# A change to a kernel

A Trainium2 kernel in Tile for eight cores. Each change is traced through the code before it is run; then its result is given, and at the end why.

## The inputs

From the reference program:

~~~python
kernel_name = 'mk_adj_preln_d2_adj_r2_c40eba'
_drawn_inputs = setup_float32
def setup_float32(seed: int=0):
    np.random.seed(seed)
    _w = jnp.asarray
    def _rec_inputs():
        import jax
        import jax.numpy as jnp
        _gk = jax.random.key(0)
        x = -0.0002037 + 1 * jax.random.normal(jax.random.fold_in(_gk, 1), (5000, 128), jnp.float32)
        _a = jax.random.bernoulli(jax.random.fold_in(_gk, 2), 0.0032, (5000, 5000))
        _af = _a.astype(jnp.float32)
        adj = _af
        return (x, adj)
    x, adj = _rec_inputs()
    def _L0_gnn_setup():
        import jax, jax.numpy as jnp
        import numpy as np
        N = 5000
        F = 128
        C = 16
        AL = 0.1
        EPS = 1e-12
        key = jax.random.key(0)
        k1, k2, k3, k4 = jax.random.split(key, 4)
        A = (jax.random.uniform(k1, (N, N)) > 0.99).astype(jnp.float32)
        x = jax.random.normal(k2, (N, F), dtype=jnp.float32)
        h0 = jax.random.normal(k3, (N, F), dtype=jnp.float32)
        labels = jax.random.randint(k4, (N,), 0, C)
        y = jax.nn.one_hot(labels, C, dtype=jnp.float32)
        return {'input': x, 'A': A, 'h0': h0, 'y': y}
    _L0_gnn_all = _L0_gnn_setup()
    _L0_gnn_in = {k: v for k, v in _L0_gnn_all.items() if k in ('h0', 'y')}
    del _L0_gnn_all
    def _L1_gnn_setup():
        import jax, jax.numpy as jnp
        import numpy as np
        N = 4096
        D = 128
        ALPHA = 0.2
        NEG_INF = -9000000000000000.0
        key = jax.random.key(0)
        k1, k2, k3, k4, k5, k6 = jax.random.split(key, 6)
        inputs = jax.random.normal(k1, (N, D), dtype=jnp.float32)
        adj = (jax.random.uniform(k2, (N, N)) < 32.0 / N).astype(jnp.float32)
        adj = jnp.maximum(adj, jnp.eye(N, dtype=jnp.float32))
        cmt_weight = jax.random.uniform(k3, (N, 1), dtype=jnp.float32)
        W = jax.random.normal(k4, (D, D), dtype=jnp.float32) * (1.0 / np.sqrt(D))
        a1 = jax.random.normal(k5, (D, 1), dtype=jnp.float32) * 0.1
        a2 = jax.random.normal(k6, (D, 1), dtype=jnp.float32) * 0.1
        return {'inputs': inputs, 'adj': adj, 'cmt_weight': cmt_weight, 'W': W, 'a1': a1, 'a2': a2}
    _L1_gnn_all = _L1_gnn_setup()
    _L1_gnn_in = {k: v for k, v in _L1_gnn_all.items() if k in ('cmt_weight', 'W', 'a1', 'a2')}
    del _L1_gnn_all
    return {'x': x, 'adj': adj, 'L0_gnn_h0': _L0_gnn_in['h0'], 'L0_gnn_y': _L0_gnn_in['y'], 'L1_gnn_cmt_weight': _L1_gnn_in['cmt_weight'], 'L1_gnn_W': _L1_gnn_in['W'], 'L1_gnn_a1': _L1_gnn_in['a1'], 'L1_gnn_a2': _L1_gnn_in['a2']}
def setup_float32(seed=0):
    import zlib
    import numpy as np
    out = dict(_drawn_inputs(seed))
    spreads = {}
    factors = {'L1_gnn_a1': 3.676}
    for name, (base, spread) in spreads.items():
        noise = np.random.default_rng([zlib.crc32(name.encode()), seed]).standard_normal(out[name].shape)
        drawn = base * np.exp(spread * noise) if base else spread * noise
        out[name] = jnp.asarray(drawn.astype(out[name].dtype))
    for name, factor in factors.items():
        out[name] = (out[name] * factor).astype(out[name].dtype)
    return out
def setup_inputs():
    return {k: jnp.asarray(v).astype(jnp.bfloat16) for k, v in setup_float32(0).items()}
~~~

## The kernel

This version passes the check below.

~~~python
import math
from contextlib import ExitStack
import concourse.bass as bass
from concourse import mybir
from concourse.masks import make_identity
AF = mybir.ActivationFunctionType
ALU = mybir.AluOpType
AX = mybir.AxisListType
BF = mybir.dt.bfloat16
F32 = mybir.dt.float32
U16 = mybir.dt.uint16
ET = mybir.EngineType
N, D, C = 5000, 128, 16
NT, NB, P = 40, 5, 128
NR = 8
TAIL = N - P
DUP = NT * P - N
PW = 136
HW_ = PW // 2
F0 = 40.0
RMAX = math.exp(0.8 * F0)
EPS = 1e-5
TINY = 1e-30
RW = 64
E1 = 3
def input_shard_spec():
    return {}
def kernel(tc, ins, outs):
    nc = tc.nc
    V, S, G, T = nc.vector, nc.scalar, nc.gpsimd, nc.tensor
    x, adj, h0, y = ins["x"], ins["adj"], ins["L0_gnn_h0"], ins["L0_gnn_y"]
    W, a1, a2 = ins["L1_gnn_W"], ins["L1_gnn_a1"], ins["L1_gnn_a2"]
    out = outs[0]
    pid = nc.partition_id()
    base4 = nc.s_assert_within(pid * 640 + 4 * P - (pid // 7) * DUP, 0, TAIL,
                               skip_runtime_bounds_check_because="4480 + 512 - 120 is the largest value, at pid 7")
    def row0(b):
        return pid * 640 + b * P if b < 4 else base4
    with (
        tc.sbuf_pool(name="cst", bufs=1) as cst,
        tc.sbuf_pool(name="big", bufs=1) as big,
        tc.sbuf_pool(name="sml", bufs=2) as sml,
        tc.tile_pool(name="drm", bufs=1, space=bass.MemoryType.DRAM) as drm,
        tc.psum_pool(name="pst", bufs=1) as pst,
        ExitStack() as late,
        ExitStack() as early,
    ):
        xs = big.tile([P, NB, D], BF, name="xs")
        hown = cst.tile([P, NB, D], BF, name="hown")
        at = big.tile([P, NB, NT, P], BF, name="at")
        ph1 = early.enter_context(tc.sbuf_pool(name="ph1", bufs=1))
        h = ph1.tile([P, NT, D], BF, name="h")
        attn = cst.tile([P, NB, P], BF, name="attn")
        yt = cst.tile([P, NT, 32], BF, name="yt")
        wn = cst.tile([P, D], BF, name="wn")
        av = cst.tile([P, 2], BF, name="av")
        h0s = cst.tile([P, NB, D], BF, name="h0s")
        V.memset(yt[:], 0.0)
        nc.sync.dma_start(out=xs[:, 0:4, :], in_=x[bass.ds(row0(0), 4 * P), :].rearrange("(b p) f -> p b f", p=P))
        nc.sync.dma_start(out=xs[:, 4, :], in_=x[bass.ds(row0(4), P), :])
        nc.scalar.dma_start(out=yt[:, 0:NT - 1, 0:C], in_=y[0:(NT - 1) * P, :].rearrange("(t p) c -> p t c", p=P))
        nc.scalar.dma_start(out=yt[:, NT - 1, 0:C], in_=y[TAIL:N, :])
        G.dma_start(out=wn[:], in_=W[:, :])
        G.dma_start(out=av[:, 0:1], in_=a2[:, :])
        G.dma_start(out=av[:, 1:2], in_=a1[:, :])
        S.preload_act_table_set("natural_log_exp_and_others")
        def load_at(b, lo, hi):
            nc.sync.dma_start_transpose(out=at[:, b, lo:hi, :], in_=adj[bass.ds(row0(b), P), lo * P:hi * P])
        load_at(0, 0, NT - 1)
        nc.sync.dma_start(out=attn[:, 0:4, :], in_=adj[bass.ds(row0(0), 4 * P), TAIL:N].rearrange("(b p) f -> p b f", p=P))
        nc.sync.dma_start(out=attn[:, 4, :], in_=adj[bass.ds(row0(4), P), TAIL:N])
        nc.sync.dma_start(out=h0s[:, 0:4, :], in_=h0[bass.ds(row0(0), 4 * P), :].rearrange("(b p) f -> p b f", p=P))
        nc.sync.dma_start(out=h0s[:, 4, :], in_=h0[bass.ds(row0(4), P), :])
        ident = cst.tile([P, P], BF, name="ident")
        tn = cst.tile([P, P], BF, name="tn")
        V.memset(tn[:], TINY * N / P)
        onesb = cst.tile([P, P], BF, name="onesb")
        V.memset(onesb[:], 1.0)
        epst = cst.tile([P, 1], F32, name="epst")
        V.memset(epst[:], EPS)
        negone = cst.tile([P, 1], F32, name="negone")
        V.memset(negone[:], -1.0)
        val = cst.tile([P, NT], BF, name="val")
        V.memset(val[:], 1.0)
        V.memset(val[0:DUP, NT - 1:NT], 0.0)
        vlast = cst.tile([P, RW], BF, name="vlast")
        V.memset(vlast[:], 1.0)
        V.memset(vlast[0:DUP, :], 0.0)
        vown = cst.tile([P, NB], F32, name="vown")
        V.tensor_copy(out=vown[:], in_=val[:, bass.ds(pid * NB, NB)])
        y4 = cst.tile([P, 10, P], BF, name="y4")
        own4 = cst.tile([P, NB, P], BF, name="own4")
        wcat = cst.tile([P, D + 2], BF, name="wcat")
        xh = cst.tile([P, NB, D], F32, name="xh")
        x1 = cst.tile([P, NB, D], F32, name="x1")
        x1p = cst.tile([P, NB, D], F32, name="x1p")
        x1d = drm.tile([NB * P, D], F32, name="x1d")
        payf = [cst.tile([P, n, HW_], F32, name=f"payf{k}") for k, n in enumerate((E1, NB - E1))]
        every = [big.tile([P, NR, n, HW_], F32, name=f"every{k}") for k, n in enumerate((E1, NB - E1))]
        for t in payf:
            V.memset(t[:], 0.0)
        rrow = cst.tile([P, NB, P], BF, name="rrow")
        fin = [cst.tile([P, n, D], BF, name=f"fin{k}") for k, n in enumerate((3, 2))]
        free = at[:].rearrange("p b t i -> p (b t i)")
        gath = [free[:, 0:3072].rearrange("p (r b f) -> p r b f", r=NR, f=D),
                free[:, 3072:5120].rearrange("p (r b f) -> p r b f", r=NR, f=D)]
        gv = free[:, 5120:11520].rearrange("p (k n) -> p k n", n=NB * P)
        xwv = free[:, 11520:19200].rearrange("p (k n) -> p k n", n=NB * P)
        rlv = free[:, 19200:25600].rearrange("p (k n) -> p k n", n=NB * P)
        mk = big.tile([P, NT, NB, P], BF, name="mk")
        with tc.psum_pool(name="psA", bufs=1) as psA, tc.psum_pool(name="psS", bufs=1) as psS:
            def y_prep():
                for q0, q1 in ((0, 8), (8, 10)):
                    tp = psA.tile([P, 8, P], BF, name="acc", bufs=2)
                    for q in range(q0, q1):
                        T.transpose(tp[:, q - q0, :], yt[:, 4 * q:4 * q + 4, :].rearrange("p a c -> p (a c)"), ident[:])
                    S.activation(out=y4[:, q0:q1, :], in_=tp[:, 0:q1 - q0, :], func=AF.Copy)
                yown = cst.tile([P, NB, 4, 32], BF, name="yown")
                V.tensor_copy(out=yown[:], in_=yt[:, bass.ds(pid * NB, NB), None, :].to_broadcast([P, NB, 4, 32]))
                tp = psA.tile([P, 8, P], BF, name="acc", bufs=2)
                for b in range(NB):
                    T.transpose(tp[:, b, :], yown[:, b, :, :].rearrange("p a c -> p (a c)"), ident[:])
                S.activation(out=own4[:], in_=tp[:, 0:NB, :], func=AF.Copy)
            def w_prep():
                tp = psA.tile([P, 8, P], BF, name="acc", bufs=2)
                T.transpose(tp[:, 0, :], wn[:], ident[:])
                wt = cst.tile([P, P], BF, name="wt")
                V.tensor_copy(out=wt[:], in_=tp[:, 0, :])
                tpf = psA.tile([P, 2], F32, name="acc", bufs=2)
                T.matmul(tpf[:], lhsT=wt[:], rhs=av[:], start=True, stop=True)
                V.tensor_copy(out=wcat[:, 0:D], in_=wn[:])
                V.tensor_copy(out=wcat[:, D:D + 2], in_=tpf[:])
            def tail_prep():
                tp = psA.tile([P, 8, P], BF, name="acc", bufs=2)
                for b in range(NB):
                    T.transpose(tp[:, b, :], attn[:, b, :], ident[:])
                V.tensor_copy(out=at[:, :, NT - 1, :], in_=tp[:, 0:NB, :])
            def warm(n):
                wm = psA.tile([P, D], F32, name="acc", bufs=2)
                for _ in range(n):
                    T.matmul(wm[:], lhsT=ident[:], rhs=onesb[:], start=True, stop=True)
            def ln_own():
                st = sml.tile([P, NB, 6], F32, name="st")
                for t in range(NB):
                    V.bn_stats(out=st[:, t, :], in_=xs[:, t, :])
                mv = sml.tile([P, 4, NB], F32, name="mv")
                s, d, m2, _ = (mv[:, k, :] for k in range(4))
                V.tensor_tensor(out=d, in0=st[:, :, 1], in1=st[:, :, 4], op=ALU.subtract)
                V.tensor_tensor(out=m2, in0=st[:, :, 2], in1=st[:, :, 5], op=ALU.add)
                V.tensor_tensor(out=s, in0=st[:, :, 1], in1=st[:, :, 4], op=ALU.add)
                V.tensor_tensor(out=d, in0=d, in1=d, op=ALU.mult)
                V.scalar_tensor_tensor(out=m2, in0=d, scalar=32.0, in1=m2, op0=ALU.mult, op1=ALU.add)
                rs = sml.tile([P, NB], F32, name="rs")
                S.activation(out=rs[:], in_=m2, func=AF.Ln, scale=1.0 / D, bias=epst[:])
                S.activation(out=rs[:], in_=rs[:], func=AF.Exp, scale=-0.5)
                V.tensor_tensor(out=rs[:], in0=rs[:], in1=vown[:], op=ALU.mult)
                nmr = sml.tile([P, NB], F32, name="nmr")
                V.scalar_tensor_tensor(out=nmr[:], in0=s, scalar=-0.5, in1=rs[:], op0=ALU.mult, op1=ALU.mult)
                for t in range(NB):
                    if t < 3:
                        V.tensor_scalar(out=hown[:, t, :], in0=xs[:, t, :], scalar1=rs[:, t:t + 1],
                                        scalar2=nmr[:, t:t + 1], op0=ALU.mult, op1=ALU.add)
                    else:
                        S.activation(out=hown[:, t, :], in_=xs[:, t, :], func=AF.Relu,
                                     scale=rs[:, t:t + 1], bias=nmr[:, t:t + 1])
                V.tensor_scalar(out=hown[:, 0:3, :], in0=hown[:, 0:3, :], scalar1=0.0, scalar2=None, op0=ALU.max)
            LAG = 4
            THIRDS = ((0, 3, 6), (3, 6, 18), (6, 10, 32))
            tiles = {}
            ct = pst.tile([P, 3, 136], F32, name="ct")
            rsums = psA.tile([P, 8, RW], F32, name="rsums")
            def scores(b, t, mid=lambda: None):
                q0, q1, _ = THIRDS[t]
                ss = ph1.tile([P, 16, P], BF, name="ss", bufs=LAG + 2)
                ab = ph1.tile([P, 16, P], BF, name="ab", bufs=LAG)
                tiles[b, t] = ss, ab
                sp = [psS.tile([P, 4, P], F32, name=f"sp{g}") for g in range(4)]
                def half(gs):
                    for q in range(q0, q1):
                        for g in gs:
                            T.matmul(sp[g][:, q - q0, :], lhsT=y4[32 * g:32 * g + 32, q, :],
                                     rhs=own4[32 * g:32 * g + 32, b, :], start=True, stop=True,
                                     tile_position=(32 * g, 0))
                    for g in gs:
                        S.activation(out=ss[:, g:4 * (q1 - q0):4, :], in_=sp[g][:, 0:q1 - q0, :], func=AF.Copy)
                half((0, 1))
                mid()
                half((2, 3))
            def share(b, t):
                q0, q1, p0 = THIRDS[t]
                return q0, q1, p0 + 4 * (b == NB - 1 and t == 2)
            def mult(b, t):
                q0, q1, p0 = share(b, t)
                ss, ab = tiles[b, t]
                n, k = 4 * (q1 - q0), p0 - 4 * q0
                G.tensor_tensor(out=ss[:, k:n, :], in0=ss[:, k:n, :], in1=at[:, b, p0:4 * q1, :], op=ALU.mult)
                V.tensor_tensor(out=ss[:, 0:k, :], in0=ss[:, 0:k, :], in1=at[:, b, 4 * q0:p0, :], op=ALU.mult)
            def absol(b, t):
                q0, q1, _ = THIRDS[t]
                ss, ab = tiles[b, t]
                n = 4 * (q1 - q0)
                V.tensor_scalar(out=ab[:, 0:n, :].bitcast(U16), in0=ss[:, 0:n, :].bitcast(U16),
                                scalar1=0x7FFF, scalar2=None, op0=ALU.bitwise_and)
            def prod(b, t):
                q0, q1, _ = THIRDS[t]
                ss, ab = tiles[b, t]
                if t == 0:
                    tiles[b] = psA.tile([P, D], F32, name="acc", bufs=2), rsums[:, b, :]
                for j in range(4 * q0, 4 * q1):
                    T.matmul(tiles[b][0][:], lhsT=ss[:, j - 4 * q0, :], rhs=h[:, j, :], start=(j == 0), stop=(j == NT - 1))
            def rowsum(b, t):
                q0, q1, _ = THIRDS[t]
                ss, ab = tiles[b, t]
                for j in range(4 * q0, 4 * q1):
                    T.matmul(tiles[b][1], lhsT=ab[:, j - 4 * q0, :], rhs=vlast[:] if j == NT - 1 else onesb[:, 0:RW], start=(j == 0), stop=(j == NT - 1))
            def chain(b):
                acc, rsum = tiles[b]
                ri = sml.tile([P, 1], F32, name="ri")
                st = sml.tile([P, 6], F32, name="st2")
                mv = sml.tile([P, 2], F32, name="mv2")
                rs = sml.tile([P, 1], F32, name="rs2")
                rs8 = sml.tile([P, 2], F32, name="rs8")
                rsv = sml.tile([P, 1], F32, name="rsv")
                rsb = sml.tile([P, 1], BF, name="rsb")
                z = sml.tile([P, D], BF, name="z")
                zt = sml.tile([P, P], BF, name="zt")
                r = sml.tile([P, 1], F32, name="r")
                dd = sml.tile([P, 1], F32, name="dd")
                dg = sml.tile([P, P], BF, name="dg")
                pk, bb = (0, b) if b < E1 else (1, b - E1)
                pay = payf[pk][:].bitcast(BF)
                pf = payf[pk][:, bb, D // 2 + 1:D // 2 + 4]
                held = {}
                def bank():
                    if not held:
                        cb = ct[:, b, :] if b < 3 else psS.tile([P, 512], F32, name=f"sp{b - 3}")
                        held.update(cb=cb, wp=cb[:, 0:D + 2])
                    return held["cb"], held["wp"]
                def s0():
                    V.tensor_scalar(out=ri[:], in0=rsum[:, 0:1], scalar1=1e-12, scalar2=1.0 / 0.9, op0=ALU.max, op1=ALU.mult)
                def s1():
                    V.reciprocal(out=ri[:], in_=ri[:])
                def s2():
                    V.scalar_tensor_tensor(out=x1[:, b, :], in0=acc[:], scalar=ri[:], in1=xh[:, b, :],
                                           op0=ALU.mult, op1=ALU.add)
                    nc.sync.dma_start(out=x1d[b * P:(b + 1) * P, :], in_=x1[:, b, :])
                def s3():
                    V.bn_stats(out=st[:], in_=x1[:, b, :])
                def s4():
                    V.bn_aggr(out=mv[:], in_=st[:])
                def s4a():
                    S.activation(out=rs[:], in_=mv[:, 1:2], func=AF.Ln, bias=epst[:])
                    S.activation(out=rs[:], in_=rs[:], func=AF.Exp, scale=-0.5)
                def s5():
                    V.tensor_scalar(out=z[:], in0=x1[:, b, :], scalar1=mv[:, 0:1], scalar2=0.0, op0=ALU.subtract, op1=ALU.max)
                def s5a():
                    G.tensor_scalar(out=rs8[:, 0:1], in0=rs[:], scalar1=0.8, scalar2=None, op0=ALU.mult)
                    G.tensor_scalar(out=rs8[:, 1:2], in0=rs[:], scalar1=0.2, scalar2=None, op0=ALU.mult)
                    G.tensor_tensor(out=rsv[:], in0=rs[:], in1=vown[:, b:b + 1], op=ALU.mult)
                    G.tensor_tensor(out=rsb[:], in0=rs[:], in1=vown[:, b:b + 1], op=ALU.mult)
                def s6():
                    cb, wp = bank()
                    T.transpose(cb[:, 0:P // 2].bitcast(BF), z[:], ident[:])
                def s6a():
                    cb, wp = bank()
                    V.tensor_copy(out=zt[:], in_=cb[:, 0:P // 2].bitcast(BF))
                def s7():
                    cb, wp = bank()
                    T.matmul(wp, lhsT=zt[:], rhs=wcat[:], start=True, stop=True)
                    T.matmul(cb[:, D + 2:D + 3], lhsT=z[:], rhs=rsb[:], start=True, stop=True)
                def s7b():
                    cb, wp = bank()
                    S.activation(out=dd[:], in_=wp[:, D:D + 1], func=AF.Exp, scale=rs8[:, 1:2])
                    S.activation(out=r[:], in_=wp[:, D + 1:D + 2], func=AF.Exp, scale=rs8[:, 0:1])
                    S.activation(out=pf[:, 1:2], in_=wp[:, D:D + 1], func=AF.Exp, scale=rs8[:, 0:1])
                    S.activation(out=pf[:, 0:1], in_=wp[:, D:D + 1], func=AF.Copy, scale=rs[:])
                    S.activation(out=pf[:, 2:3], in_=cb[:, D + 2:D + 3], func=AF.Copy)
                    if b < NB - 1:
                        S.activation(out=pay[:, bb, D:D + 1], in_=dd[:], func=AF.Copy)
                def s7a():
                    cb, wp = bank()
                    V.tensor_scalar(out=pay[:, bb, 0:D], in0=wp[:, 0:D], scalar1=rsv[:], scalar2=dd[:], op0=ALU.mult, op1=ALU.mult)
                    if b == NB - 1:
                        V.tensor_scalar(out=pay[:, bb, D:D + 1], in0=dd[:], scalar1=vown[:, b:b + 1], scalar2=None, op0=ALU.mult)
                def s8():
                    V.tensor_scalar(out=r[:], in0=r[:], scalar1=RMAX, scalar2=None, op0=ALU.min)
                    V.tensor_scalar(out=dg[:], in0=ident[:], scalar1=r[:], scalar2=None, op0=ALU.mult)
                def s9():
                    cb, wp = bank()
                    T.matmul(cb[:, 0:P], lhsT=onesb[:], rhs=dg[:], start=True, stop=True)
                def s9a():
                    cb, wp = bank()
                    S.activation(out=rrow[:, b, :], in_=cb[:, 0:P], func=AF.Copy)
                return {(1, "v"): s0, (1, "a"): s1, (1, "b"): s2, (1, "c"): s3, (2, "v"): s4, (2, "a"): s5,
                        (3, "m"): s4a, (3, "q"): s6, (3, "c"): s5a, (4, "v"): s6a, (5, "m"): s7, (5, "e"): s7b,
                        (6, "v"): s7a, (6, "a"): s8, (7, "q"): s9, (8, "m"): s9a}
            live = []
            def slot(i, name):
                for i0, c in live:
                    if (i - i0, name) in c:
                        c[i - i0, name]()
            def mask(b, t):
                lo, hi = 4 * THIRDS[t][0], 4 * THIRDS[t][1]
                V.tensor_scalar(out=mk[:, lo:hi, b, :], in0=at[:, b, lo:hi, :], scalar1=0.0, scalar2=None, op0=ALU.is_gt)
            def gprep(b, eng):
                eng.tensor_tensor(out=gv[:, 0:NR, b * P:(b + 1) * P], in0=mk[:, 4::NB, b, :],
                                  in1=rrow[:, b, None, :].to_broadcast([P, NR, P]), op=ALU.mult)
                eng.tensor_tensor(out=gv[:, NR:NR + 2, b * P:(b + 1) * P], in0=mk[:, 3 * NB + 2::4 * NB, b, :],
                                  in1=rrow[:, b, None, :].to_broadcast([P, 2, P]), op=ALU.mult)
            with tc.manual_schedule(engines={ET.PE, ET.Activation, ET.DVE, ET.Pool}):
                make_identity(nc, ident[:])
                ln_own()
                y_prep()
                w_prep()
                with tc.collective(replica_groups=[list(range(8))], shared_outs=[h[:]], sems=1) as ch:
                    ch.remote_dma_broadcast_einops(h[:].rearrange("p (r b) f -> p r b f", r=NR), hown[:],
                                                   remote_sem=ch.sems[0], repeat="R p b f -> S p R b f")
                    ch.wait_inc(ch.sems[0], 16, acquire=[h[:]])
                for b in range(1, NB):
                    cuts = (0, NT - 1) if b < NB - 1 else (0, 24, NT - 1)
                    for lo, hi in zip(cuts, cuts[1:]):
                        load_at(b, lo, hi)
                order = [(b, t) for b in range(NB) for t in range(3)]
                def send(k):
                    cc.remote_dma_broadcast_einops(every[k][:], payf[k][:], remote_sem=cc.sems[k], repeat="R p b f -> S p R b f")
                last = len(order)
                LATE_MASKS = {14: (3, 0), 15: (3, 1), 16: (3, 2), 20: (4, 0), 21: (4, 1), 22: (4, 2)}
                made = 0
                for i in range(last + LAG + 9):
                    lag = LAG if i < 8 else 3 if i < 11 else 2
                    done = []
                    while made < min(i - lag + 1, last):
                        done.append(order[made])
                        made += 1
                    def mid():
                        slot(i, "m")
                        for d in done:
                            prod(*d)
                    if i < last:
                        scores(*order[i], mid=mid)
                    else:
                        mid()
                    for d in done:
                        rowsum(*d)
                    if i == 2:
                        tail_prep()
                    if i == 3:
                        V.scalar_tensor_tensor(out=xh[:], in0=h0s[:], scalar=0.1, in1=xs[:], op0=ALU.mult, op1=ALU.add)
                    slot(i, "p")
                    slot(i, "v")
                    slot(i, "e")
                    if i < last:
                        mult(*order[i])
                    slot(i, "a")
                    if 1 <= i < last + 1:
                        absol(*order[i - 1])
                    slot(i, "b")
                    if 1 <= i < last + 1 and order[i - 1][0] < 3:
                        mask(*order[i - 1])
                    slot(i, "c")
                    live += [(i, chain(b)) for b, t in done if t == 2]
                    slot(i, "q")
                    if i == last:
                        cc = late.enter_context(tc.collective(
                            replica_groups=[list(range(8))], shared_outs=[t[:] for t in every] + gath, sems=4))
                    if i == 17:
                        send(0)
                    if i == 16:
                        gprep(0, G)
                    if i == 17:
                        gprep(1, G)
                    if i == 20:
                        gprep(2, G)
                    if i == 22:
                        send(1)
                    if i in LATE_MASKS:
                        mask(*LATE_MASKS[i])
                    if i == 23:
                        gprep(3, V)
                gprep(4, V)
            nc.sync.dma_start(out=x1p[:], in_=x1d[:].rearrange("(p b) f -> p b f", b=NB))
        with tc.psum_pool(name="ps2", bufs=1, reuse_waits="tile") as ps2:
            for k in range(2):
                cc.wait_inc(cc.sems[k], 16, acquire=[every[k][:]])
            accs = ps2.tile([P, NB, 512], F32, name="accs")
            started = set()
            def gather_rows(w, r, k, t):
                for b in range(NB):
                    T.matmul(accs[:, b, 0:D + 1], lhsT=w[:, b::NB], rhs=every[k][:].bitcast(BF)[:, r, t, 0:D + 1],
                             start=(b not in started), stop=False)
                    started.add(b)
            rr = rrow[:].rearrange("p b i -> p (b i)")
            nx = nr = 0
            for k, n in enumerate((E1, NB - E1)):
                for r in range(NR):
                    for t in range(n):
                        jt = r * NB + k * E1 + t
                        mj = mk[:, jt, :, :].rearrange("p b i -> p (b i)")
                        e = every[k][:, r, t, D // 2 + 2:D // 2 + 3]
                        if k * E1 + t == 4 or (k * E1 + t == 2 and r in (3, 7)):
                            g = gv[:, r if k else NR + r // 4, :]
                            w = rlv[:, nr, :]
                            nr += 1
                            S.activation(out=w, in_=g, func=AF.Relu, scale=e, bias=negone[:])
                            gather_rows(mj, r, k, t)
                        else:
                            w = xwv[:, nx % 12, :]
                            nx += 1
                            V.tensor_scalar(out=w, in0=rr, scalar1=e, scalar2=1.0, op0=ALU.mult, op1=ALU.max)
                            eng = G if k * E1 + t == 1 or (k and r in (1, 4, 6)) else V
                            eng.tensor_tensor(out=w, in0=w, in1=mj, op=ALU.mult)
                        gather_rows(w, r, k, t)
            ut = cst.tile([P, 2], F32, name="ut")
            for k in range(2):
                V.tensor_reduce(out=ut[:, k:k + 1], in_=every[k][:, :, :, D // 2 + 3], axis=AX.XY, op=ALU.add)
            V.tensor_tensor(out=ut[:, 0:1], in0=ut[:, 0:1], in1=ut[:, 1:2], op=ALU.add)
            utb = cst.tile([P, P], BF, name="utb")
            V.tensor_scalar(out=utb[:], in0=onesb[:], scalar1=ut[:, 0:1], scalar2=TINY, op0=ALU.mult, op1=ALU.mult)
            for b in range(NB):
                T.matmul(accs[:, b, 0:D], lhsT=utb[:], rhs=wn[:], start=False, stop=False)
                T.matmul(accs[:, b, D:D + 1], lhsT=tn[:], rhs=onesb[:, 0:1], start=False, stop=True)
            rd = cst.tile([P, NB], F32, name="rd")
            for k, (b0, b1) in enumerate(((0, 3), (3, 5))):
                V.reciprocal(out=rd[:, b0:b1], in_=accs[:, b0:b1, D])
                nu = sml.tile([P, 3, D], F32, name="nu")
                for b in range(b0, b1):
                    S.activation(out=nu[:, b - b0, :], in_=accs[:, b, 0:D], func=AF.Relu, scale=rd[:, b:b + 1])
                V.tensor_tensor(out=fin[k][:], in0=nu[:, 0:b1 - b0, :], in1=x1p[:, b0:b1, :], op=ALU.add)
                cc.remote_dma_broadcast_einops(gath[k], fin[k][:], remote_sem=cc.sems[2 + k], repeat="R p b f -> S p R b f")
            for k, (b0, b1) in enumerate(((0, 3), (3, 5))):
                cc.wait_inc(cc.sems[2 + k], 16, acquire=[gath[k]])
                nb = b1 - b0
                eng = (nc.sync, nc.scalar)[k]
                eng.dma_start(out=out[0:7 * 640, :].rearrange("(r p b) f -> p r b f", r=7, b=NB)[:, :, b0:b1, :],
                              in_=gath[k][:, 0:7, :, :])
                eng.dma_start(out=out[4480:4990, :].rearrange("(p b) f -> p b f", b=NB)[:, b0:b1, :],
                              in_=gath[k][0:102, 7, :, :])
                if k == 0:
                    eng.dma_start(out=out[4990:4992, :][None], in_=gath[k][102:103, 7, 0:2, :])
                    eng.dma_start(out=out[4992:4993, :][None], in_=gath[k][126:127, 7, 2:3, :])
                else:
                    eng.dma_start(out=out[4993:4995, :][None], in_=gath[k][126:127, 7, 0:2, :])
                eng.dma_start(out=out[4995:5000, :][None][:, b0:b1, :], in_=gath[k][127:128, 7, :, :])
~~~

## The check

Each version is built for the chip and then run in the instruction-level simulator with its race detector on. The run must end, and the outputs must be finite and agree with the reference within bounds. A version can fail by a data race, a semaphore race, a deadlock, NaN or inf, wrong values, a read of memory that it has not written, or a refusal by the build. The simulator fills memory that was never written with NaN and refuses most reads of bytes that still belong to an earlier tile. Tile gives a tile its slot at its first write; tiles of one tag take their slots in the order in which the code first writes them, while other ready work may be reordered; a deadlock over slots is found when the kernel is built. The race detector takes semaphore waits and drains, with what follows from them, as order. Queue order serves between TensorE's matmuls and transposes, except in the row-tile case below; on another engine it does not order a compute instruction's write after an earlier compute instruction's read, whatever the distance. It also counts as data races, when nothing orders them, two engines on one PSUM bank and 32-partition quadrant, reads included; two matmuls from different row tiles of one tiling mode into one bank and quadrant; and two Pool instructions in which different Q7 cores both read or both write the same 16 partitions, the cores being counted from each operand's start partition. A wait on an engine's compute instruction covers its earlier compute instructions. Most reads of SBUF or PSUM bytes last written under another tensor's name are refused, padding included.

## Change 1, to the kernel above

~~~diff
--- before.py
+++ after.py
@@ -78,6 +78,9 @@
         V.memset(onesb[:], 1.0)
         epst = cst.tile([P, 1], F32, name="epst")
         V.memset(epst[:], EPS)
+        lnc = cst.tile([P, 2], F32, name="lnc")
+        V.memset(lnc[:, 0:1], math.log(0.8))
+        V.memset(lnc[:, 1:2], math.log(0.2))
         negone = cst.tile([P, 1], F32, name="negone")
         V.memset(negone[:], -1.0)
         val = cst.tile([P, NT], BF, name="val")
@@ -220,7 +223,7 @@
                 mv = sml.tile([P, 2], F32, name="mv2")
                 rs = sml.tile([P, 1], F32, name="rs2")
                 rs8 = sml.tile([P, 2], F32, name="rs8")
-                rsv = sml.tile([P, 1], F32, name="rsv")
+                ln = sml.tile([P, 1], F32, name="ln")
                 rsb = sml.tile([P, 1], BF, name="rsb")
                 z = sml.tile([P, D], BF, name="z")
                 zt = sml.tile([P, P], BF, name="zt")
@@ -249,15 +252,18 @@
                 def s4():
                     V.bn_aggr(out=mv[:], in_=st[:])
                 def s4a():
-                    S.activation(out=rs[:], in_=mv[:, 1:2], func=AF.Ln, bias=epst[:])
-                    S.activation(out=rs[:], in_=rs[:], func=AF.Exp, scale=-0.5)
+                    S.activation(out=ln[:], in_=mv[:, 1:2], func=AF.Ln, bias=epst[:])
+                    S.activation(out=rs[:], in_=ln[:], func=AF.Exp, scale=-0.5)
+                    S.activation(out=rs8[:, 0:1], in_=ln[:], func=AF.Exp, scale=-0.5, bias=lnc[:, 0:1])
+                    S.activation(out=rs8[:, 1:2], in_=ln[:], func=AF.Exp, scale=-0.5, bias=lnc[:, 1:2])
+                    if b < NB - 1:
+                        S.activation(out=rsb[:], in_=ln[:], func=AF.Exp, scale=-0.5)
                 def s5():
                     V.tensor_scalar(out=z[:], in0=x1[:, b, :], scalar1=mv[:, 0:1], scalar2=0.0, op0=ALU.subtract, op1=ALU.max)
                 def s5a():
-                    G.tensor_scalar(out=rs8[:, 0:1], in0=rs[:], scalar1=0.8, scalar2=None, op0=ALU.mult)
-                    G.tensor_scalar(out=rs8[:, 1:2], in0=rs[:], scalar1=0.2, scalar2=None, op0=ALU.mult)
-                    G.tensor_tensor(out=rsv[:], in0=rs[:], in1=vown[:, b:b + 1], op=ALU.mult)
-                    G.tensor_tensor(out=rsb[:], in0=rs[:], in1=vown[:, b:b + 1], op=ALU.mult)
+                    if b == NB - 1:
+                        V.tensor_tensor(out=rsb[:], in0=rs[:], in1=vown[:, b:b + 1], op=ALU.mult)
+                        V.tensor_tensor(out=rs[:], in0=rs[:], in1=vown[:, b:b + 1], op=ALU.mult)
                 def s6():
                     cb, wp = bank()
                     T.transpose(cb[:, 0:P // 2].bitcast(BF), z[:], ident[:])
@@ -279,7 +285,7 @@
                         S.activation(out=pay[:, bb, D:D + 1], in_=dd[:], func=AF.Copy)
                 def s7a():
                     cb, wp = bank()
-                    V.tensor_scalar(out=pay[:, bb, 0:D], in0=wp[:, 0:D], scalar1=rsv[:], scalar2=dd[:], op0=ALU.mult, op1=ALU.mult)
+                    V.tensor_scalar(out=pay[:, bb, 0:D], in0=wp[:, 0:D], scalar1=rs[:], scalar2=dd[:], op0=ALU.mult, op1=ALU.mult)
                     if b == NB - 1:
                         V.tensor_scalar(out=pay[:, bb, D:D + 1], in0=dd[:], scalar1=vown[:, b:b + 1], scalar2=None, op0=ALU.mult)
                 def s8():
@@ -327,7 +333,7 @@
                 LATE_MASKS = {14: (3, 0), 15: (3, 1), 16: (3, 2), 20: (4, 0), 21: (4, 1), 22: (4, 2)}
                 made = 0
                 for i in range(last + LAG + 9):
-                    lag = LAG if i < 8 else 3 if i < 11 else 2
+                    lag = LAG if i < 8 else 3 if i < 11 else 2 if i < last else 1
                     done = []
                     while made < min(i - lag + 1, last):
                         done.append(order[made])
@@ -338,10 +344,13 @@
                             prod(*d)
                     if i < last:
                         scores(*order[i], mid=mid)
+                        for d in done:
+                            rowsum(*d)
                     else:
-                        mid()
-                    for d in done:
-                        rowsum(*d)
+                        for d in done:
+                            prod(*d)
+                        if not done:
+                            slot(i, "m")
                     if i == 2:
                         tail_prep()
                     if i == 3:
@@ -349,11 +358,15 @@
                     slot(i, "p")
                     slot(i, "v")
                     slot(i, "e")
+                    if 1 <= i < last + 1:
+                        absol(*order[i - 1])
+                    if i >= last and done:
+                        for d in done:
+                            rowsum(*d)
+                        slot(i, "m")
+                    slot(i, "a")
                     if i < last:
                         mult(*order[i])
-                    slot(i, "a")
-                    if 1 <= i < last + 1:
-                        absol(*order[i - 1])
                     slot(i, "b")
                     if 1 <= i < last + 1 and order[i - 1][0] < 3:
                         mask(*order[i - 1])
~~~

### Trace

**Step 1. The hunks, in order.**
- `lnc` is added: [P, 2] F32 in pool `cst`, two V memsets of log 0.8 and log 0.2.
- Tag `rsv` of `sml` goes and tag `ln` ([P, 1] F32, bufs 2) arrives.
- `s4a` becomes four or five ACT instructions writing `ln`, `rs`, both columns of `rs8`, and `rsb` when b < 4.
- `s5a` loses its four Pool instructions. For b = 4 only, two V instructions write `rsb` and then `rs` in place.
- `s7a` takes `rs` instead of `rsv`.
- `lag` is 1 from i = 15 on.
- For i >= 15, `prod` comes first. `rowsum` and slot "m" move behind "v", "e" and `absol` when `done` is not empty.
- `absol` and slot "a" move ahead of `mult`.

**Step 2. `lnc`.** Who writes it before its first read? `V.memset(lnc[:, 0:1], math.log(0.8))` and its twin cover both columns, ahead of the manual schedule. `bias=lnc[:, 0:1]` is a [P, 1] per-partition operand, which ACTIVATE takes. Space grows by one small padded tile. The large tiles are `at` and `mk` at 51200 bytes each, `ss` 24576, `ab` 16384, `every` 10880 and `h` 10240. With the rest the total is about 196 KB of roughly 213 KB, so there is room.

**Step 3. Values of `s4a`.** With ln = Ln(var + EPS), Exp(-0.5·ln) is rs, and adding log 0.8 in the exponent gives 0.8·rs. The Trainium skill's ScalarE page states the form func(scale·in + bias) and puts exp and ln in the one preloaded set, so the bias goes in after the scale, as needed. `rs8` columns 0 and 1 therefore hold 0.8·rs and 0.2·rs, as before.

**Step 4. The dropped mask for b < 4.** Formerly `rsv` and `rsb` were rs times `vown[:, b:b + 1]`. `val` is 1 except at `val[0:DUP, NT - 1:NT]`, which is column 39. `vown` takes columns pid·5 to pid·5+4, so column 39 is pid 7, b = 4. For b < 4 the factor is 1 on every core, and both the direct `rsb` and the unmasked `rs` are equal to what stood there.

**Step 5. `rs` masked in place for b = 4.** Does any later reader want the unmasked value? The readers after `s5a` (3, "c") are `s7b` (5, "e") and `s7a` (6, "v"). `s7a` wants the masked one. `s7b` has `S.activation(out=pf[:, 0:1], in_=wp[:, D:D + 1], func=AF.Copy, scale=rs[:])`, and this value does change: on pid 7, partitions 0 to 119 become 0. `pf` begins at float column D // 2 + 1 = 65, so the altered column is 65. The readers of `every` take bf16 columns 0:129 (floats 0 to 64), float 66 (`D // 2 + 2`) and float 67 (`D // 2 + 3`). Nobody reads 65, so the change in value has no reader. `dd`, `r` and float 66 use `rs8`, which ACT wrote from `ln`, not from `rs`.

**Step 6. Order around that write.** The first V instruction reads `rs` and the second overwrites it. V queue order alone would not serve for a write after a read. These are ordinary tile accesses, though, and Tile tracks RAW, WAR and WAW and emits the semaphores; `manual_schedule` fixes engine order, and nothing printed takes the tracking away. ACT's four `s4a` writes precede V's reads, and `s7` reads `rsb` at (5, "m"), later in the code. Both V inputs start at partition 0, in SBUF.

**Step 7. `done` by hand.** i = 4..7 give one each, made = 4. At i = 8, lag 3 gives 4 and 5. At 9 and 10 come 6 and 7. At 11, lag 2 gives 8 and 9. At 12, 13 and 14 come 10, 11 and 12. At i = 15, lag 1: min(15, 15) = 15, so `done` holds 13 and 14. After that it is empty. Chains begin at i0 = 6, 8, 11, 13 and 15 (formerly 16 for b = 4).

**Step 8. Does i = 15 read anything too early?** `prod(4, 2)` reads `ss` 14, multiplied by `mult` at i = 14. `rowsum(4, 2)` reads `ab` 14, which `absol(*order[14])` writes at i = 15; the new code puts `absol` before that `rowsum`. `ab` 13 was written at i = 14. Had `rowsum` remained in front of `absol`, this would be a read of an unwritten tile; its moved place closes that.

**Step 9. Slot "m" after "e" at i = 15.** `s7` must precede `s7b` at offset 5. At i = 15 the offsets are 9, 7, 4 and 2, and "m" has entries only at 3, 5 and 8. Nothing runs there. For i >= 16, `if not done: slot(i, "m")` runs before "v" and "e", so `s7` still precedes `s7b`.

**Step 10. `absol` and "a" before `mult`.** At a middle trip, i = 7, `absol` reads `ss` 6, whose `mult` ran at i = 6; `mult` 7 touches another `ss` slot. `tail_prep` at i = 2 still precedes `mult(0, 2)`, which reads at column 39. `s1` stays behind `s0`, `s5` behind `s4` and `s8` behind `s7b`. At i = 15, slot "a" follows "m", with only `s5` of b = 3 in it.

**Step 11. Slots.** Could a first write come in the code before the last use of the tile it replaces?
- `ab`, 4 slots: `absol` at i replaces ab(i-5), whose `rowsum` ran by i-1.
- `ss`, 6 slots: replaced i-6 was used by i-2.
- `sml`, 2 slots: the narrowest gap is now b = 2 to b = 4, 11 to 15, four trips. `rs` lives from (3, "m") to (6, "v"), three trips: b = 2 ends at 17, b = 4 writes at 18. `z` runs 2 to 5, `rs8` and `rsb` 3 to 5, `dg` 6 to 7. All fit.
- `acc`: b = 4 begins at i = 14, b = 2 was last read at 12.
- `sp1` for b = 4 is first written at i = 18; the last `scores` is at 14.

Every dependence points back in the code, and the engines follow the code, so no cycle forms.

**Step 12. PSUM.** `rsums` is one bank of 8·64 floats. Group b = 3 ends at i = 13 and group 4 runs from 14 to 15 in order, so no `start` clears an open group. `s0` of b = 3 on V at i = 14 shares the bank with PE; Tile serializes such a same-bank pair, two engines within one tile. `sp0` and `sp1` are separate banks.

**Step 13. Sends.** For b = 4, `s7b` is at 20, `s7a` at 21 and `s9a` at 23. `send(1)` at 22 is after both payload writers; b = 3 finished at 19. `send(0)` at 17 follows `s7a` of b = 2 in the same trip. `gprep(4, V)` comes after the loop. The `cc` semaphores, their counts and their waits are not altered.

**Step 14. Weighing.** No fault was found. The riskiest new access is the in-place masking of `rs` for b = 4 ahead of `s7b`; it is closed by the gather reading `0:D + 1` and float columns 66 and 67 only. Second is `rowsum` of `ab` 14 with lag 1, closed by `absol` standing before it. The forecast is a pass.

Verdict before the run: it passes the check (chance of passing: 91 in 100).

### Result

The version passed the check.

## Why change 1 passed

A near version read memory that it had not written, or went out of bounds:

~~~text
concourse.bass_interp.WorkerFailure: Worker process crashed during simulation: 1 (exit code 1), 2 (exit code 1), 3 (exit code 1), 4 (exit code 1), 5 (exit code 1), 6 (exit code 1), 7 (exit code 1), 8 (exit code 1)
Worker 1 raised RuntimeError: Attempt to read data for sbuf tensor ab_1067 (id: 121) accessed memory that's potentially conflicting with
- ab_765 (line 178, id: 89)
(The other workers' errors are in this exception's `raised`, and on stderr.)
~~~

From that version to this one:

~~~diff
--- before.py
+++ after.py
@@ -350,7 +350,6 @@
                         for d in done:
                             prod(*d)
-                        for d in done:
-                            rowsum(*d)
-                        slot(i, "m")
+                        if not done:
+                            slot(i, "m")
                     if i == 2:
                         tail_prep()
@@ -362,4 +361,8 @@
                     if 1 <= i < last + 1:
                         absol(*order[i - 1])
+                    if i >= last and done:
+                        for d in done:
+                            rowsum(*d)
+                        slot(i, "m")
                     slot(i, "a")
                     if i < last:
~~~

The place most likely to break is trip i = 15. With `2 if i < last else 1`, `made` goes from 13 to 15, so `done` holds order[13] and order[14]. `rowsum` of order[14] reads `ab`, which `absol(*order[i - 1])` first writes in that same trip. The passing version puts the block `if i >= last and done:` with its `rowsum` after `absol`.

The near version ran `rowsum` directly after `prod`, ahead of `absol`. Its run refused a read of `ab_1067` as conflicting with `ab_765`. The message does not give trips. These are likely order[14] and order[10], since `ab` has `bufs=LAG`, that is 4, and 14 − 10 = 4. The deciding rule is the check's: a tile takes its slot at its first write, and most reads of bytes still belonging to an earlier tile are refused, as this read of `ab` was.

Slot "m" moved too but is empty at i = 15: the live offsets are 9, 7, 4 and 2, and "m" has entries at 3, 5 and 8. From i = 16, `if not done:` restores it ahead of "e", so `s7` precedes `s7b`.

The other risk, zeroing `rs` in place before `pf[:, 0:1]` is formed, changes the value of only float column 65 of the payload. The gather reads bf16 `0:D + 1`, and the rest reads floats 66 and 67.

The trace in hindsight. The forecast was right. Step 8 decided it: it found that `rowsum(4, 2)` needs `ab` 14 from the same trip's `absol`, and named the moved line that closes it; the near version's message shows that failure. Recounted: `done` per trip, chain starts 6, 8, 11, 13 and 15, the slot lifetimes, and payload column 65 all agree with the code. The pass settles step 2's conclusion that the tiles fit, though not its estimated total. It says nothing about a run on the chip, which is not run.

To carry over. When a software pipeline's lag is shortened to 1 in its drain, check that each consumer pulled into a trip stands after the producer of that same trip, here `rowsum` after `absol`.
